# A change to a kernel

A Trainium2 kernel in raw Bass. Each change is traced through the code before it is run; then its result is given, and at the end why.

## The inputs

From the reference program:

~~~python
kernel_name = 'mk_decoder_postln_d1_seqx_r8_329ef3'
~~~

The reference program's inputs, by name, type and shape:

~~~text
x: float32 [4, 256, 256]
ctx_1024: float32 [4, 256, 128]
L0_attn_Wq: float32 [256, 256]
L0_attn_bq: float32 [256]
L0_attn_Wk: float32 [256, 256]
L0_attn_bk: float32 [256]
L0_attn_Wv: float32 [256, 256]
L0_attn_bv: float32 [256]
L0_attn_Wo: float32 [256, 256]
L0_attn_bo: float32 [256]
L0_attn_Wi: float32 [256, 1]
L0_attn_bi: float32 [1]
L0_xattn_in_proj_w: float32 [256, 128]
L0_xattn_conv_w: float32 [256, 4]
L0_xattn_conv_b: float32 [256]
L0_xattn_x_proj_w: float32 [40, 256]
L0_xattn_dt_proj_w: float32 [256, 8]
L0_xattn_dt_proj_b: float32 [256]
L0_xattn_A_log: float32 [256, 16]
L0_xattn_D: float32 [256]
L0_ffn_router_w: float32 [256, 8]
L0_ffn_router_b: float32 [8]
L0_ffn_expert_w: float32 [8, 256, 256]
L0_ffn_expert_b: float32 [8, 256]
L0_ffn_out_w: float32 [256, 256]
L0_ffn_out_b: float32 [256]
~~~

## The kernel

This version passes the check below. Parts that the changes do not touch are left out, as marked.

~~~python
from contextlib import ExitStack
import numpy as np
import concourse.bass as bass
from concourse import mybir
F32 = mybir.dt.float32
F32R = mybir.dt.float32r
BF16 = mybir.dt.bfloat16
ALU = mybir.AluOpType
ACT = mybir.ActivationFunctionType
AX = mybir.AxisListType
P = 128
B, S, H = 4, 256, 256
DC = 128
TOK = B * S
NT = TOK // P
HC = H // P
NH, HD = 16, 16
HPC = P // HD
TIDX = max(1, int(S * 0.2))
MINTOK = 32
SLOTS = 52
PAIRS = NH // 2
UNUSED = 12
SC = 2 * SLOTS
NS, TAPS, DR = 16, 4, 8
E = 8
HALF = TOK // 2
HT = NT // 2
NPAIR = NS // 2
ITER = 2 * NPAIR
EPS = 1e-5
LAG = 2
MOE0 = NPAIR + LAG + 2
PER_ITER = 2
DIRECT = MOE0
UNITS = HT * E // 2
TURN_AFTER = {17: 2, 20: 3, 22: 4, 25: 5, 29: 6}
PROJ_AFTER = {18: 2, 21: 3, 23: 4, 26: 5, 30: 6}
RESIDUAL_AFTER = {17: 2, 20: 3, 23: 4, 26: 5, 30: 6}
NORM_AFTER = {18: 2, 22: 3, 24: 4, 27: 5, 31: 6}
BIAS = 64
A_INP, A_CW, A_CB, A_XP, A_DTB, A_AL, A_D, A_END = np.cumsum([0, H, 2 * TAPS, 2, 2 * P, 2, 2 * NS, 2]).tolist()
C_ID, C_WI, C_BQ, C_BI, C_M8, C_IOTA, C_TRI, C_VM, C_VD, C_TR8, C_ON2, C_END = np.cumsum(
    [0, P, 2 * P, 2, 1, HPC, SLOTS, 2 * S, 2, 2, E * E, P]).tolist()
def decoder_layer(nc, ctxT, pkA, dtpT, pkC, xT, x, wq, wk, wv, wo, rows, headones, sel, bo, ob, ew, rw, ow, eb, rb, out):
    with ExitStack() as ctx:
        def sb(name, shape, dt=F32):
            return ctx.enter_context(nc.sbuf_tensor(name, shape, dt))
        def psum(name, shape):
            return ctx.enter_context(nc.psum_tensor(name, shape, F32))
        def sem(name):
            return ctx.enter_context(nc.semaphore(name))
        psS = psum("psS", [P, 4, 512])
        psB = psum("psB", [P, 512])
        psA = psum("psA", [P, 3, 512])
# ... lines 56 to 83 left out
        ident = c[:, C_ID:C_ID + P]
# ... lines 85 to 103 left out
        s_eb = du[BIAS:P, :, :].rearrange("p e t -> p (e t)")
        psm = sb("psm", [P, 2, 512])
        r1 = dtl = psm[:, :, :].rearrange("p e l -> p (e l)")
        impc = sb("impc", [P, NT])
        junk = sb("junk", [P, S])
# ... lines 109 to 117 left out
        QT = sb("QT", [P, HC, TOK])
# ... lines 119 to 121 left out
        Vbd = sb("Vbd", [SC, B * PAIRS, 2, HD + 1])
        mx = sb("mx", [P, NH])
        mTn = sb("mTn", [NH, P], F32R)
        Pm = sb("Pm", [P, PAIRS, SC])
        s_dtpT = Pm[:, 0:3, :].rearrange("p j s -> p (j s)")[:, 0:H]
        s_ho = Pm[0:NH, :, :].rearrange("p (m j) s -> p m (j s)", m=HC)
        PT = sb("PT", [SC, PAIRS, P])
        s_rows = PT[0:1, 0:4, :].rearrange("p (i j) t -> p i (j t)", i=2)
        rden = sb("rden", [P, NH])
        On = junk
        OT = sb("OT", [P, HC, P])
# ... lines 133 to 153 left out
        cT = OT
        names = ["ctxT", "pkA", "dtpT", "pkC", "xT", "x", "wq", "wk", "wv", "wo", "rows", "ho", "sel", "bo", "ob",
                 "rw", "rb", "ow", "eb"]
        L = {n: sem("ld_" + n) for n in names}
        inproj_mm, xc_ok, th_ok, u_ok, xdbl_mm = sem("inproj_mm"), sem("xc_ok"), sem("th_ok"), sem("u_ok"), sem("xdbl_mm")
        part1_ok, dtl_ok, rest_ok, part2_ok, bc_ok = (sem(n) for n in ("part1_ok", "dtl_ok", "rest_ok", "part2_ok", "bc_ok"))
        dt_mm, spm_ok, spe_ok, spl_ok, delta_ok, du_ok = (sem(n) for n in ("dt_mm", "spm_ok", "spe_ok", "spl_ok", "delta_ok", "du_ok"))
        aexp_ok, aneg_ok, diag_ok, prep_ok = (sem(n) for n in ("aexp_ok", "aneg_ok", "diag_ok", "prep_ok"))
        imp_mm, imp_ok, impc_mm, onehot_ok, qt_mm, qt_ok = (sem(n) for n in ("imp_mm", "imp_ok", "impc_mm", "onehot_ok", "qt_mm", "qt_ok"))
        xsel_mm, xs_ok, kt_mm, v_mm, bdk_ok, vbd_ok, ho_ok = (sem(n) for n in ("xsel_mm", "xs_ok", "kt_mm", "v_mm", "bdk_ok", "vbd_ok", "ho_ok"))
        score_mm, max_ok, mT_mm, mTn_ok, shift_mm, probs_ok, pT_mm, pT_ok, av_mm, on_ok, oT_mm, oT_ok, wo_mm = (
            sem(n) for n in ("score_mm", "max_ok", "mT_mm", "mTn_ok", "shift_mm", "probs_ok", "pT_mm", "pT_ok", "av_mm",
                             "on_ok", "oT_mm", "oT_ok", "wo_mm"))
        xb_ok, y1_ok, mv1_ok, rs1_ok, x1_ok, zt_ok, z_ok = (sem(n) for n in ("xb_ok", "y1_ok", "mv1_ok", "rs1_ok", "x1_ok", "zt_ok", "z_ok"))
        b_mm, bb_ok, c_mm, dA_ok, dBu_ok, scan_ok, prod_ok, sum_mm = (
            sem(n) for n in ("b_mm", "bb_ok", "c_mm", "dA_ok", "dBu_ok", "scan_ok", "prod_ok", "sum_mm"))
        ysum_ok, yg_ok, yT_mm, y2_ok, rs2_ok, x2_ok, x2T_mm, x2h_ok, x2l_ok, x2b_ok = (
            sem(n) for n in ("ysum_ok", "yg_ok", "yT_mm", "y2_ok", "rs2_ok", "x2_ok", "x2T_mm", "x2h_ok", "x2l_ok", "x2b_ok"))
        hi_ok, lo_ok, rt_mm, lg_ok, ls_ok, le_ok, gate_ok = (sem(n) for n in ("hi_ok", "lo_ok", "rt_mm", "lg_ok", "ls_ok", "le_ok", "gate_ok"))
        ex_mm, ge_ok, mix_ok, cT_mm, cT_ok, ow_mm, y3_ok, rs3_ok, fin_ok = (
            sem(n) for n in ("ex_mm", "ge_ok", "mix_ok", "cT_mm", "cT_ok", "ow_mm", "y3_ok", "rs3_ok", "fin_ok"))
        mv2_ok, mv3_ok, ewh_ok, ewl_ok, ebh_ok, ebl_ok, top_ok = (
            sem(n) for n in ("mv2_ok", "mv3_ok", "ewh_ok", "ewl_ok", "ebh_ok", "ebl_ok", "top_ok"))
        lgT_ok, lgt_mm, nm_ok, count_ok = (sem(n) for n in ("lgT_ok", "lgt_mm", "nm_ok", "count_ok"))
        stats_ok, stats2_ok, rden_ok = sem("stats_ok"), sem("stats2_ok"), sem("rden_ok")
        psm_ok = [sem(f"psm{e}_ok") for e in range(2)]
        ew_ld = [sem(f"ld_ew{q}") for q in range(4)]
        dve_step, pool_step, stored = sem("dve_step"), sem("pool_step"), sem("stored")
        X4 = [psS[:, 2 * e:2 * e + 2, :].rearrange("p n (b l) -> p (n b) l", b=2) for e in range(2)]
        yps = [psS[:, e, :] for e in range(2)]
        def turned(t):
            return (psA if t < HT else psS)[:, (t % HT) // 2, (t % 2) * H:(t % 2 + 1) * H]
        def pair_end(t):
            return t - t % 2 + 2
        def router_bank(hb):
            return psA[:, 2, :] if hb == 0 else psS[:, 2, :]
        def expert_bank(i):
            return psA[:, i % 2, :] if i < UNITS else (psS[:, 3, :], psA[:, 0, :], psA[:, 1, :], psS[:, 2, :])[i % 4]
# ... lines 192 to 195 left out
        def _(sp):
# ... lines 197 to 201 left out
            for dst, src, n in ((s_eb, eb, "eb"), (s_x[:], x, "x"), (s_wk[:], wk, "wk"), (s_wv[:], wv, "wv"),
                                (s_wo[:], wo, "wo")):
                sp.dma_start(dst, src).then_inc(L[n], 16)
            sp.wait_ge(qt_mm, 4)
# ... lines 206 to 211 left out
        def _(pe):
            def in_proj(e):
                for n in range(2):
                    mm = pe.matmul(psS[:, 2 * e + n, :], a[:, A_INP + e * P:A_INP + (e + 1) * P],
                                   s_ctxT[:, n * 512:(n + 1) * 512], start=True, stop=True)
                mm.then_inc(inproj_mm, 1)
            def importance(n):
                dst = psB[:, :] if n == 0 else psA[:, 0, :]
                for k in range(HC):
                    mm = pe.matmul(dst, c[:, C_WI + k * P:C_WI + (k + 1) * P], s_xT[:, k, n * 512:(n + 1) * 512],
                                   start=k == 0, stop=k == HC - 1)
                mm.then_inc(imp_mm, 1)
            def queries(i):
                m, n = i // 2, i % 2
                if i >= 2:
                    pe.wait_ge(qt_ok, i - 1)
                if i == 1:
                    pe.wait_ge(imp_ok, 2)
                for k in range(HC):
                    mm = pe.matmul(psA[:, 2 if n == 0 else 0, :], s_wq[:, k, m * P:(m + 1) * P],
                                   s_xT[:, k, n * 512:(n + 1) * 512], start=k == 0, stop=k == HC - 1)
                mm.then_inc(qt_mm, 1)
            def x_proj(e):
                pe.wait_ge(u_ok, e + 1)
                if e == 0:
                    pe.wait_ge(xc_ok, 1)
                for n in range(2):
                    mm = pe.matmul(psS[:, n, :], a[:, A_XP + e * P:A_XP + (e + 1) * P], u[:, e, n * 512:(n + 1) * 512],
                                   start=e == 0, stop=e == 1)
                    if e == 1:
                        mm.then_inc(xdbl_mm, 1)
            def delta_proj(e):
                for n in range(2):
                    bank = 2 + n if e == 0 else n
                    mm = pe.matmul(psS[:, bank, :], s_dtpT[32:32 + DR, e * P:(e + 1) * P],
                                   dtl[32:32 + DR, n * 512:(n + 1) * 512], start=True, stop=True)
                mm.then_inc(dt_mm, 1)
            def bcast_b(k, j):
                hb, n = k // NPAIR, 2 * (k % NPAIR) + j
                if 2 * k + j >= 1:
                    pe.wait_ge(bb_ok, 2 * k + j)
                pe.matmul(psB[:, :], s_sel[:, n, :], stack[:, hb * 512:(hb + 1) * 512],
                          start=True, stop=True).then_inc(b_mm, 1)
            def bcast_c(k):
                hb, p = k // NPAIR, k % NPAIR
                if k >= 1:
                    pe.wait_ge(prod_ok, 2 * k)
                for j in range(2):
                    mm = pe.matmul(psS[:, 2 + j, :], s_sel[:, NS + 2 * p + j, :], stack[:, hb * 512:(hb + 1) * 512],
                                   start=True, stop=True)
                mm.then_inc(c_mm, 1)
            def skip_sum(hb):
                for e in range(2):
                    if hb == 1:
                        pe.wait_ge(ysum_ok, e + 1)
                    pe.matmul(yps[e], diagD[:, e, :], u[:, e, hb * 512:(hb + 1) * 512], start=True, stop=False)
            def state_sum(k, e):
                pe.wait_ge(psm_ok[e], k + 1)
                pe.matmul(yps[e], ident, psm[:, e, :], start=False, stop=k % NPAIR == NPAIR - 1).then_inc(sum_mm, 1)
            def direct_sum(k):
                pe.wait_ge(prod_ok, 2 * k + 1)
                for j in range(2):
                    mm = pe.matmul(yps[0], ident, hs[:, 0, j * 512:(j + 1) * 512], start=False,
                                   stop=k % NPAIR == NPAIR - 1 and j == 1)
                mm.then_inc(sum_mm, 1)
            def scores(un):
                b, t = un // 2, un
                if un >= 1:
                    pe.wait_ge(pT_ok, un)
                for m in range(HC):
                    mm = pe.matmul(psA[:, m, 0:HPC * SLOTS], QT[:, m, t * P:(t + 1) * P],
                                   bdK[:, m * B + b, :, :], start=True, stop=True)
                mm.then_inc(score_mm, 1)
            def max_turn(un):
                pe.wait_ge(max_ok, un + 1)
                if un >= 2:
                    pe.wait_ge(oT_ok, un - 1)
                pe.transpose(psA[0:NH, 2, 0:P], mx[:, :], ident).then_inc(mT_mm, 1)
            def shift(un):
                pe.wait_ge(mTn_ok, un + 1)
                for m in range(HC):
                    mm = pe.matmul(psA[:, m, 0:HPC * SLOTS], mTn[:, :], ho_r[:, m, :], start=False, stop=True,
                                   skip_group_check=True)
                mm.then_inc(shift_mm, 1)
            def probs_turn(un):
                pe.wait_ge(probs_ok, un + 1)
                for j in range(PAIRS):
                    mm = pe.transpose(psA[0:SC, j // 4, (j % 4) * P:(j % 4 + 1) * P], Pm[:, j, :], ident)
                mm.then_inc(pT_mm, 1)
            def mix_values(un):
                pe.wait_ge(pT_ok, un + 1)
                if un >= 1:
                    pe.wait_ge(oT_ok, un)
                    pe.wait_ge(y1_ok, un)
                for j in range(PAIRS):
                    mm = pe.matmul(psA[:, 2, P + 34 * j:P + 34 * (j + 1)], PT[:, j, :],
                                   Vbd[:, (un // 2) * PAIRS + j, :, :], start=True, stop=True)
                mm.then_inc(av_mm, 1)
            def out_turn(un):
                pe.wait_ge(on_ok, un + 1)
                for m in range(HC):
                    mm = pe.transpose(psA[:, 2, m * P:(m + 1) * P], On[:, m * P:(m + 1) * P], ident)
                mm.then_inc(oT_mm, 1)
            def out_proj(un):
                pe.wait_ge(oT_ok, un + 1)
                for m in range(HC):
                    mm = pe.matmul(psA[:, 2, 256:512], OT[:, m, :], s_wo[:, m, :], start=m == 0, stop=m == HC - 1)
                mm.then_inc(wo_mm, 1)
# ... lines 320 to 330 left out
            for t in range(NT):
                mm = pe.transpose(psA[:, 1, t:t + 1], imp[0:1, t * P:(t + 1) * P], ident[0:1, 0:1])
            mm.then_inc(impc_mm, 1)
            queries(1)
# ... lines 335 to 343 left out
            pe.wait_ge(L["sel"], 16)
            bcast_b(0, 0)
            queries(3)
            bcast_b(0, 1)
            bcast_b(1, 0)
            bcast_b(1, 1)
            pe.wait_ge(onehot_ok, 1)
            pe.wait_ge(prep_ok, 1)
            pe.wait_ge(L["x"], 16)
            pe.wait_ge(qt_ok, 4)
            for k in range(HC):
                if k == 1:
                    pe.wait_ge(delta_ok, 1)
                    bcast_c(0)
                for b in range(B):
                    for q in range(2):
# ... lines 360 to 383 left out
            def values(b):
                dst = psA[0:SC, b // 2, (b % 2) * H:(b % 2 + 1) * H]
                for k in range(HC):
                    pe.matmul(dst, xs[:, k, b, :, :], s_wv[:, k, :], start=k == 0, stop=False)
                pe.matmul(dst, occ[:, b, :, :], s_rows[0:1, 1, :], start=False, stop=True).then_inc(v_mm, 1)
            values(0)
            def y_turns(hb):
                pe.wait_ge(yg_ok, 2 * (hb + 1))
                if hb == 0:
                    pe.wait_ge(pT_ok, NT)
                else:
                    pe.wait_ge(ysum_ok, 4)
                for t in range(hb * HT, (hb + 1) * HT):
                    b, q = t // 2, t % 2
                    for e in range(2):
                        mm = pe.transpose(turned(t)[:, e * P:(e + 1) * P],
                                          yg[:, e, (b % 2) * S + q * P:(b % 2) * S + (q + 1) * P], ident)
                    mm.then_inc(yT_mm, 1)
            def x2_turn(t):
                pe.wait_ge(x2_ok, t + 1)
                pe.wait_ge(y2_ok, pair_end(t))
                for m in range(HC):
                    mm = pe.transpose(turned(t)[:, m * P:(m + 1) * P], x2[:, t, m * P:(m + 1) * P], ident)
                mm.then_inc(x2T_mm, 1)
            def router(hb):
                if hb == 0:
                    pe.wait_ge(hi_ok, 1)
                    pe.wait_ge(lo_ok, 1)
                    pe.wait_ge(y1_ok, NT)
                else:
                    pe.wait_ge(prod_ok, 2 * ITER)
                pe.wait_ge(x2l_ok, HT * (hb + 1))
                i = 0
                for m in range(HC):
                    for xx in (x2h[hb], x2l[hb]):
                        for ww in (rw_hi, rw_lo):
                            i += 1
                            mm = pe.matmul(router_bank(hb)[0:E, :], ww[:, m, :], xx[:, :, m, :], start=i == 1, stop=i == 4 * HC)
                mm.then_inc(rt_mm, 1)
            def router_turn(hb):
                pe.wait_ge(lgT_ok, hb + 1)
                for t in range(HT):
                    mm = pe.transpose(router_bank(hb)[:, t * E:(t + 1) * E], lgT[:, t * P:(t + 1) * P], ident[0:E, 0:E])
                mm.then_inc(lgt_mm, 1)
            def expert_pair(i):
                t, q = i // (E // 2), i % (E // 2)
                if i == 0:
                    pe.wait_ge(ebl_ok, 1)
                    pe.wait_ge(x2l_ok, HT)
                elif 2 <= i < UNITS:
                    pe.wait_ge(ge_ok, i - 1)
                elif UNITS <= i < UNITS + 4:
                    pe.wait_ge(ge_ok, UNITS)
                    pe.wait_ge(prod_ok, 2 * ITER)
                    if i == UNITS + 3:
                        pe.wait_ge(lg_ok, 2)
                elif i >= UNITS + 4:
                    pe.wait_ge(ge_ok, i - 3)
                cols = slice(q * 512, (q + 1) * 512)
                dst = expert_bank(i)
                pe.matmul(dst, ones2r[:, :], eb_st[:, cols], start=True, stop=False)
                for m in range(HC):
                    pe.matmul(dst, x2h[t // HT][:, t % HT, m, :], ew_hi[:, m, cols], start=False, stop=False)
                    pe.matmul(dst, x2h[t // HT][:, t % HT, m, :], ew_lo[:, m, cols], start=False, stop=False)
                    mm = pe.matmul(dst, x2l[t // HT][:, t % HT, m, :], ew_hi[:, m, cols], start=False, stop=m == HC - 1)
                mm.then_inc(ex_mm, 1)
            def mixed_turn(t):
                pe.wait_ge(mix_ok, E * (t + 1))
                if t == 0:
                    pe.wait_ge(lg_ok, 1)
                if t >= 1:
                    pe.wait_ge(y3_ok, t)
                for m in range(HC):
                    mm = pe.transpose(psA[:, 2, m * P:(m + 1) * P], cmb[:, t % 2, m * P:(m + 1) * P], ident)
                mm.then_inc(cT_mm, 1)
            def mixed_proj(t):
                if t == 0:
                    pe.wait_ge(L["ow"], 16)
                pe.wait_ge(cT_ok, t + 1)
                if t >= 1:
                    pe.wait_ge(y3_ok, t)
                for m in range(HC):
                    mm = pe.matmul(psA[:, 2, H:2 * H], cT[:, m, :], s_ow[:, m, :], start=m == 0, stop=m == HC - 1)
                mm.then_inc(ow_mm, 1)
            for k in range(ITER):
                first, second = k - LAG, k - LAG - 1
                if first >= 2 and first < NT:
                    scores(first)
                if 1 <= k <= DIRECT:
                    state_sum(k - 1, 0)
                if first == 0:
                    pe.wait_ge(bdk_ok, 1)
                    pe.wait_ge(vbd_ok, 1)
                    pe.wait_ge(ho_ok, 1)
                if first in (0, 1):
                    scores(first)
                if 1 <= k < ITER - 2:
                    bcast_b(k + 2, 0)
                if 0 <= first < NT:
                    max_turn(first)
                if k >= 1:
                    state_sum(k - 1, 1)
                if k == 1:
                    values(1)
                if 0 <= first < NT:
                    shift(first)
                if 0 <= second < NT:
                    mix_values(second)
                if k >= MOE0:
                    expert_pair(PER_ITER * (k - MOE0))
                if k >= DIRECT:
                    direct_sum(k)
                if k == MOE0 - 1:
                    for t in range(HT):
                        x2_turn(t)
                if 1 <= k < ITER - 2:
                    bcast_b(k + 2, 1)
                if 0 <= first < NT:
                    probs_turn(first)
                if second == 0:
                    pe.wait_ge(L["wo"], 16)
                if 0 <= second < NT:
                    out_turn(second)
                    out_proj(second)
                if k == NPAIR:
                    skip_sum(1)
                if k == MOE0 - 2:
                    y_turns(0)
                if k == MOE0 + 3:
                    mixed_turn(0)
                if k >= MOE0:
                    expert_pair(PER_ITER * (k - MOE0) + 1)
                if k == 1:
                    values(2)
                if 1 <= k < ITER - 1:
                    bcast_c(k + 1)
                if k == 1:
                    values(3)
                if k == MOE0 + 3:
                    mixed_proj(0)
                if k == MOE0 - 1:
                    router(0)
                    router_turn(0)
            state_sum(ITER - 1, 1)
            expert_pair(8)
            expert_pair(9)
            y_turns(1)
            mixed_turn(1)
            expert_pair(10)
            mixed_proj(1)
            expert_pair(11)
            for t in range(HT, NT):
                x2_turn(t)
            expert_pair(12)
            expert_pair(13)
            router(1)
# ... lines 540 to 551 left out
        def _(act):
# ... lines 553 to 555 left out
            def exps(k, e):
                hb, p = k // NPAIR, k % NPAIR
                act.wait_ge(aneg_ok, 1)
                if k >= 1:
                    act.wait_ge(scan_ok, 2 * (k - 1) + e + 1)
                for j in range(2):
                    o = dA[:, e, j, :, 1:]
                    i = delta[:, e, hb * 512:(hb + 1) * 512].rearrange("p (b l) -> p b l", b=2)[:, :, 1:]
                    x_ = act.activation(o, i, ACT.Exp, scale=aneg[:, e * NS + 2 * p + j:e * NS + 2 * p + j + 1])
                x_.then_inc(dA_ok, 1)
            def copy_b(k, j):
                act.wait_ge(b_mm, 2 * k + j + 1)
                if k >= 2:
                    act.wait_ge(dBu_ok, 2 * (k - 1))
                act.copy(Bb[:, k % 2, j * 512:(j + 1) * 512], psB[:, :]).then_inc(bb_ok, 1)
            def weight_high(q):
                act.wait_ge(ew_ld[q], 16)
                act.copy(ew_hi[:, q // 2, (q % 2) * TOK:(q % 2 + 1) * TOK], ew_in[q]).then_inc(ewh_ok, 1)
            def bias_high():
                act.wait_ge(L["eb"], 16)
                act.copy(eb_st[:, :], s_eb).then_inc(ebh_ok, 1)
            def router_high():
                act.wait_ge(L["rw"], 16)
                act.copy(rw_hi[:, :, :], s_rw[:, :, :])
                act.copy(ones2r[:, :], ones2[:, :]).then_inc(hi_ok, 1)
# ... lines 581 to 588 left out
            def copy_q(i):
                m, n = i // 2, i % 2
                act.wait_ge(qt_mm, i + 1)
                act.activation(QT[:, m, n * 512:(n + 1) * 512], psA[:, 2 if n == 0 else 0, :], ACT.Identity,
                               bias=c[:, C_BQ + m:C_BQ + m + 1]).then_inc(qt_ok, 1)
# ... lines 594 to 635 left out
            for d in range(2):
                act.copy(xs[:, :, :, d, :], sel_in)
                act.copy(occ[:, :, d, :], psA[0:1, 0, 0:B * SLOTS].rearrange("p (b s) -> p b s", s=SLOTS)).then_inc(xs_ok, 1)
            def block_keys():
                act.wait_ge(kt_mm, 1)
                for h in range(HPC):
                    i = act.activation(bdK[:, :, h, :], psA[:, 2, 0:HC * B * SLOTS].rearrange("p (g s) -> p g s", s=SLOTS),
                                       ACT.Copy, scale=c[:, C_M8 + h:C_M8 + h + 1])
                i.then_inc(bdk_ok, 1)
            def norm1(t):
                act.wait_ge(nm_ok, t + 1)
                act.activation(x1[:, t, :], x1[:, t, :], ACT.Identity, scale=rs1[:, t:t + 1], bias=nm1[:, t:t + 1]
                               ).then_inc(x1_ok, 1)
            def copy_sums(hb):
                for e in range(2):
                    act.wait_ge(sum_mm, 2 * (NPAIR * (hb + 1) - 1) + e + 1)
                    if hb == 1:
                        act.wait_ge(yg_ok, e + 1)
                    act.copy(ysum[:, e, :], yps[e]).then_inc(ysum_ok, 1)
            def gate_tanh(t):
                act.wait_ge(x1_ok, t + 1)
                act.activation(zt[:, t, :], x1[:, t, :], ACT.Tanh, scale=0.5).then_inc(zt_ok, 1)
            def x2_high(t):
                act.wait_ge(x2T_mm, pair_end(t))
                act.copy(x2h[t // HT][:, t % HT, :, :].rearrange("p m t -> p (m t)"), turned(t)).then_inc(x2h_ok, 1)
            def copy_logits(hb):
                if hb == 0:
                    act.wait_ge(L["rb"], 16)
                else:
                    act.wait_ge(lgt_mm, 1)
                act.wait_ge(rt_mm, hb + 1)
                act.activation(lgT, router_bank(hb)[0:E, :], ACT.Identity, bias=s_rb[:, 0:1]).then_inc(lgT_ok, 1)
            def gate_exp(hb):
                act.wait_ge(ls_ok, hb + 1)
                act.activation(le[:, :, :], ls[:, :, :], ACT.Exp).then_inc(le_ok, 1)
            def gelu(i):
                act.wait_ge(ex_mm, i + 1)
                if i >= 4:
                    act.wait_ge(mix_ok, 2 * (i - 3))
                act.activation(ge[:, i % 4, :], expert_bank(i), ACT.Gelu_apprx_tanh).then_inc(ge_ok, 1)
            def copy_mixed(t):
                act.wait_ge(cT_mm, t + 1)
                if t >= 1:
                    act.wait_ge(ow_mm, t)
                act.copy(cT[:, :, :].rearrange("p m t -> p (m t)"), psA[:, 2, 0:H]).then_inc(cT_ok, 1)
            for k in range(ITER):
                first, second = k - LAG, k - LAG - 1
                if k + 1 < ITER:
                    exps(k + 1, 0)
                if 1 <= k < ITER - 2:
                    copy_b(k + 2, 0)
                if k + 1 < ITER:
                    exps(k + 1, 1)
                if k == 0:
                    copy_b(2, 0)
                if k == 1:
                    block_keys()
                if 0 <= first < NT:
                    act.wait_ge(mT_mm, first + 1)
                    if first >= 1:
                        act.wait_ge(shift_mm, first)
                    act.mul(mTn[:, :], psA[0:NH, 2, 0:P], -1.0).then_inc(mTn_ok, 1)
                if k == MOE0:
                    gate_exp(0)
                if k == MOE0 - 1:
                    for t in range(HT):
                        x2_high(t)
                if 0 <= first < NT:
                    act.wait_ge(shift_mm, first + 1)
                    if first >= 1:
                        act.wait_ge(pT_mm, first)
                    act.activation(Pm[:, :, :].rearrange("p (m j) s -> p m (j s)", m=HC), psA[:, 0:2, 0:HPC * SLOTS],
                                   ACT.Exp, scale=float(HD) ** -0.5).then_inc(probs_ok, 1)
                if k == NPAIR:
                    copy_sums(0)
                if k + 2 < ITER:
                    copy_b(k + 2, 1)
                if 0 <= first < NT:
# ... lines 714 to 716 left out
                    act.copy(PT[:, :, :].rearrange("p (m j) s -> p m (j s)", m=2), psA[0:SC, 0:2, :]).then_inc(pT_ok, 1)
                if 0 <= second < NT:
                    act.wait_ge(oT_mm, second + 1)
                    if second >= 1:
                        act.wait_ge(wo_mm, second)
                    act.copy(OT[:, :, :].rearrange("p m t -> p (m t)"), psA[:, 2, 0:256]).then_inc(oT_ok, 1)
                if 0 <= k - LAG - 2 < NT:
                    norm1(k - LAG - 2)
                    gate_tanh(k - LAG - 2)
                if k == MOE0 - 1:
                    copy_logits(0)
                if k == MOE0 + 3:
                    copy_mixed(0)
                if k == MOE0:
                    act.wait_ge(qt_mm, 4)
                if k >= MOE0:
                    for j in range(PER_ITER):
                        gelu(PER_ITER * (k - MOE0) + j)
            copy_sums(1)
            gelu(8)
# ... lines 737 to 754 left out
        def _(dve):
            steps = [0]
            def link(ins):
                steps[0] += 1
                ins.then_inc(dve_step, 1)
                dve.wait_ge(dve_step, steps[0])
            def conv(e):
                dve.wait_ge(inproj_mm, e + 1)
                o = xc[:, e, :].rearrange("p (b l) -> p b l", b=B)
                link(dve.tensor_scalar(o, X4[e], cwh[:, e * TAPS + 3:e * TAPS + 4], cwh[:, 2 * TAPS + e:2 * TAPS + e + 1],
                                       ALU.mult, ALU.add))
                for d in range(1, TAPS):
                    i = dve.scalar_tensor_tensor(o[:, :, d:], X4[e][:, :, :S - d],
                                                 cwh[:, e * TAPS + 3 - d:e * TAPS + 4 - d], o[:, :, d:], ALU.mult, ALU.add)
                    if d < TAPS - 1:
                        link(i)
                i.then_inc(xc_ok, 1)
            def silu(e):
                dve.wait_ge(th_ok, e + 1)
                dve.scalar_tensor_tensor(u[:, e, :], th[:, e, :], 1.0, xc[:, e, :], ALU.add, ALU.mult).then_inc(u_ok, 1)
# ... lines 775 to 787 left out
            def delta_in(e):
                return psS[:, 2 if e == 0 else 0:4 if e == 0 else 2, :].rearrange("p n l -> p (n l)")
# ... lines 790 to 805 left out
            def clamped(e):
                dve.wait_ge(dt_mm, e + 1)
                dve.tensor_scalar(spm[:, e, :], delta_in(e), a[:, A_DTB + e:A_DTB + e + 1], 40.0, ALU.add,
                                  ALU.min).then_inc(spm_ok, 1)
# ... lines 810 to 820 left out
            for e in range(2):
                i = dve.tensor_scalar(diagD[:, e, :], ident, a[:, A_D + e:A_D + e + 1], None, ALU.mult)
            i.then_inc(diag_ok, 1)
            link(dve.tensor_tensor(rank[:, :], gtc[:, :], eqc[:, :], ALU.add))
# ... lines 825 to 838 left out
            def block_values():
                dve.wait_ge(v_mm, B)
                for g in range(2):
                    dve.tensor_tensor(Vbd[:, g * 2 * PAIRS:(g + 1) * 2 * PAIRS, :, 0:HD],
                                      psA[0:SC, g, :].rearrange("p (g h d) -> p g h d", h=2, d=HD),
                                      c[0:SC, C_VM:C_VM + 2].unsqueeze(1).unsqueeze(3).to_broadcast([SC, 2 * PAIRS, 2, HD]),
                                      ALU.mult)
                dve.tensor_copy(Vbd[:, :, :, HD:HD + 1],
                                c[0:SC, C_VD:C_VD + 2].unsqueeze(1).unsqueeze(3).to_broadcast([SC, B * PAIRS, 2, 1])
                                ).then_inc(vbd_ok, 1)
            def scan(k, e):
                dve.wait_ge(dA_ok, 2 * k + e + 1)
                dve.wait_ge(dBu_ok, 2 * k + e + 1)
                if k >= 1 and (e == 1 or k <= DIRECT):
                    dve.wait_ge(psm_ok[e], k)
                if k > DIRECT and e == 0:
                    dve.wait_ge(sum_mm, 2 * k - 1)
                dve.tensor_tensor_scan(hs[:, e, :], dA[:, e, :, :, :].rearrange("p j b l -> p (j b l)"), dBu[:, e, :],
                                       0.0, ALU.mult, ALU.add).then_inc(scan_ok, 1)
            def times_c(k, e):
                dve.wait_ge(c_mm, k + 1)
                dve.wait_ge(scan_ok, 2 * k + e + 1)
                dve.tensor_tensor(hs[:, e, :], hs[:, e, :], cps.rearrange("p n l -> p (n l)"), ALU.mult).then_inc(prod_ok, 1)
            def add_pair(k):
                dve.wait_ge(prod_ok, 2 * k + 1)
                if k >= 1:
                    dve.wait_ge(sum_mm, 2 * (k - 1) + 1)
                dve.tensor_tensor(psm[:, 0, :], hs[:, 0, 0:512], hs[:, 0, 512:1024], ALU.add).then_inc(psm_ok[0], 1)
            def score_max(un):
                dve.wait_ge(score_mm, un + 1)
                if un >= 1:
                    dve.wait_ge(mT_mm, un)
                dve.tensor_reduce(mx[:, :].rearrange("p (m h) -> p m h", m=HC),
                                  psA[:, 0:2, 0:HPC * SLOTS].rearrange("p m (h s) -> p m h s", s=SLOTS), AX.X, ALU.max
                                  ).then_inc(max_ok, 1)
            def attention_sums(un):
                dve.wait_ge(av_mm, un + 1)
                if un >= 1:
                    dve.wait_ge(oT_mm, un)
                if un + 1 < NT:
                    dve.wait_ge(mTn_ok, un + 2)
                o = psA[:, 2, P:P + NH * (HD + 1)].rearrange("p (h d) -> p h d", d=HD + 1)
                dve.reciprocal(rden[:, :].unsqueeze(2), o[:, :, HD:HD + 1]).then_inc(rden_ok, 1)
            def normalise(un):
                dve.wait_ge(rden_ok, un + 1)
                o = psA[:, 2, P:P + NH * (HD + 1)].rearrange("p (h d) -> p h d", d=HD + 1)
                dve.tensor_tensor(On[:, :].rearrange("p (h d) -> p h d", d=HD), o[:, :, 0:HD],
                                  rden[:, :].unsqueeze(2).to_broadcast([P, NH, HD]), ALU.mult).then_inc(on_ok, 1)
            def moments(y, mv, done):
                link(dve.bn_stats(st[:, :], y))
                dve.bn_aggr(mv, st[:, :]).then_inc(done, 1)
            def residual1(t):
                dve.wait_ge(wo_mm, t + 1)
                dve.wait_ge(xb_ok, t + 1)
                dve.tensor_tensor(x1[:, t, :], psA[:, 2, 256:512], xb[:, t, :], ALU.add).then_inc(y1_ok, 1)
            def stats1(t):
                dve.wait_ge(y1_ok, t + 1)
                dve.bn_stats(st[:, :], x1[:, t, :]).then_inc(stats_ok, 1)
            def moments1(t):
                dve.wait_ge(stats_ok, t + 1)
                dve.bn_aggr(mv1[:, t, :], st[:, :]).then_inc(mv1_ok, 1)
            def gate_z(t):
                dve.wait_ge(zt_ok, t + 1)
                dve.scalar_tensor_tensor(zt[:, t, :], zt[:, t, :], 1.0, x1[:, t, :], ALU.add, ALU.mult).then_inc(z_ok, 1)
            def gated(hb, e):
                dve.wait_ge(ysum_ok, 2 * hb + e + 1)
                dve.wait_ge(z_ok, 4 * (hb + 1))
                if hb == 1:
                    dve.wait_ge(yT_mm, HT)
                dve.scalar_tensor_tensor(yg[:, e, :].rearrange("p (b l) -> p b l", b=2),
                                         ysum[:, e, :].rearrange("p (b l) -> p b l", b=2), 0.5,
                                         zt[:, :, :].rearrange("p (b e) l -> p b e l", e=2)[:, 2 * hb:2 * hb + 2, e, :],
                                         ALU.mult, ALU.mult).then_inc(yg_ok, 1)
            def residuals2(hb):
                tiles = range(hb * HT, (hb + 1) * HT)
                for t in tiles:
                    dve.wait_ge(yT_mm, pair_end(t))
                    dve.tensor_tensor(x2[:, t, :], turned(t), x1[:, t, :], ALU.add).then_inc(y2_ok, 1)
                for t in tiles:
                    dve.wait_ge(y2_ok, t + 1)
                    dve.bn_stats(st2[:, t % HT, :], x2[:, t, :]).then_inc(stats2_ok, 1)
                for t in tiles:
                    dve.wait_ge(stats2_ok, t + 1)
                    dve.bn_aggr(mv2[:, t, :], st2[:, t % HT, :]).then_inc(mv2_ok, 1)
            def norm2(t):
                dve.wait_ge(rs2_ok, t + 1)
                dve.tensor_scalar(x2[:, t, :], x2[:, t, :], mv2[:, t, 0:1], rs2[:, t:t + 1], ALU.subtract,
                                  ALU.mult).then_inc(x2_ok, 1)
            def x2_low(t):
                dve.wait_ge(x2h_ok, pair_end(t))
                dve.tensor_tensor(x2l[t // HT][:, t % HT, :, :].rearrange("p m t -> p (m t)"), turned(t),
                                  x2h[t // HT][:, t % HT, :, :].rearrange("p m t -> p (m t)").bitcast(F32), ALU.subtract
                                  ).then_inc(x2l_ok, 1)
# ... lines 932 to 947 left out
            def gate_weights(hb):
                dve.wait_ge(le_ok, hb + 1)
                dve.wait_ge(top_ok, hb + 1)
                link(dve.tensor_tensor(le[:, :, :], le[:, :, :], rk8[:, :, :], ALU.mult))
                link(dve.tensor_reduce(gs[:, :], le[:, :, :], AX.X, ALU.add))
                link(dve.reciprocal(gr[:, :], gs[:, :]))
                link(dve.tensor_tensor(gates[:, hb * HT:(hb + 1) * HT, :], le[:, :, :],
                                       gr[:, :].unsqueeze(2).to_broadcast([P, HT, E]), ALU.mult))
            def mix_part(i, h):
                t, q = i // (E // 2), i % (E // 2)
                o, x_ = cmb[:, t % 2, :], 2 * q + h
                if x_ == 0 and t >= 2:
                    dve.wait_ge(cT_mm, t - 1)
                if h == 0:
# ... lines 962 to 969 left out
            def mix(i):
                mix_part(i, 0)
                mix_part(i, 1)
            def residual3(t):
                dve.wait_ge(ow_mm, t + 1)
                dve.wait_ge(x2b_ok, t // HT + 1)
                dve.tensor_tensor(y3[:, t % 2, :], psA[:, 2, H:2 * H], x2b[:, t, :], ALU.add).then_inc(y3_ok, 1)
                dve.wait_ge(y3_ok, t + 1)
                moments(y3[:, t % 2, :], mv3[:, t, :], mv3_ok)
            def norm3(t):
                dve.wait_ge(rs3_ok, t + 1)
                dve.tensor_scalar(fin[:, t, :], y3[:, t % 2, :], mv3[:, t, 0:1], rs3[:, t:t + 1], ALU.subtract,
                                  ALU.mult).then_inc(fin_ok, 1)
            for k in range(ITER):
                first, second = k - LAG, k - LAG - 1
                scan(k, 0)
                scan(k, 1)
                if 0 <= k - LAG - 2 < NT:
                    residual1(k - LAG - 2)
                if first == 0:
                    block_values()
                if 2 <= first < NT:
                    score_max(first)
                if 0 <= k - LAG - 2 < NT:
                    stats1(k - LAG - 2)
                if k == MOE0 - 1:
                    for t in range(HT):
                        norm2(t)
                times_c(k, 0)
                if 0 <= k - LAG - 2 < NT:
                    moments1(k - LAG - 2)
                if k > MOE0:
                    mix_part(PER_ITER * (k - MOE0 - 1), 0)
                times_c(k, 1)
                if first in (0, 1):
                    score_max(first)
                if k == MOE0:
                    gate_ranks(0)
                if k > MOE0:
                    mix_part(PER_ITER * (k - MOE0 - 1), 1)
                    mix(PER_ITER * (k - MOE0 - 1) + 1)
                if k < DIRECT:
                    add_pair(k)
                if 0 <= second < NT:
                    attention_sums(second)
                if 0 <= k - LAG - 3 < NT:
                    gate_z(k - LAG - 3)
                if 0 <= second < NT:
                    normalise(second)
                if k == NPAIR:
                    gated(0, 0)
                    gated(0, 1)
                if k == MOE0 - 2:
                    residuals2(0)
                if k == MOE0 - 1:
                    for t in range(HT):
                        x2_low(t)
                if k == MOE0:
                    gate_weights(0)
            mix(6)
# ... lines 1030 to 1060 left out
        def _(pool):
            steps = [0]
            def link(ins):
                steps[0] += 1
                ins.then_inc(pool_step, 1)
                pool.wait_ge(pool_step, steps[0])
            def rstd(mv, ve, rs, t, done, ready, n=1):
                pool.wait_ge(ready, t + n)
                link(pool.tensor_scalar(ve[:, t:t + n], mv[:, t:t + n, 1], EPS, 1.0, ALU.add, ALU.mult))
                pool.tensor_tensor(rs[:, t:t + n], ve[:, t:t + n], mhalf[:, t:t + n], ALU.pow).then_inc(done, n)
            def add_bias(hb):
                pool.wait_ge(x2_ok, HT * (hb + 1))
                pool.wait_ge(L["ob"], 16)
                pool.tensor_tensor(x2b[:, hb * HT:(hb + 1) * HT, :], x2[:, hb * HT:(hb + 1) * HT, :],
                                   s_ob[:, :].unsqueeze(1).to_broadcast([P, HT, H]), ALU.add).then_inc(x2b_ok, 1)
            def add_pair(k):
                pool.wait_ge(prod_ok, 2 * k + 2)
                if k >= 1:
                    pool.wait_ge(sum_mm, 2 * k)
                pool.tensor_tensor(psm[:, 1, :], hs[:, 1, 0:512], hs[:, 1, 512:1024], ALU.add).then_inc(psm_ok[1], 1)
            for e in range(2):
                pool.memset(dA[:, e, :, :, 0:1], 0.0)
            pool.memset(mhalf[:, :], -0.5)
            pool.memset(onescol[:, :], 1.0).then_inc(prep_ok, 1)
            pool.wait_ge(prep_ok, 1)
            for q in range(4):
                pool.wait_ge(ewh_ok, q + 1)
                part = slice((q % 2) * TOK, (q % 2 + 1) * TOK)
                pool.tensor_tensor(ew_lo[:, q // 2, part], ew_in[q], ew_hi[:, q // 2, part].bitcast(F32),
                                   ALU.subtract).then_inc(ewl_ok, 1)
            pool.wait_ge(ebh_ok, 1)
# ... lines 1092 to 1096 left out
            pool.wait_ge(L["bo"], 16)
            for k in range(ITER):
                hb = k // NPAIR
                for e in range(2):
                    pool.wait_ge(du_ok, e + 1)
                    pool.wait_ge(bb_ok, 2 * k + 2)
                    if k >= 1:
                        pool.wait_ge(scan_ok, 2 * (k - 1) + e + 1)
                    pool.tensor_tensor(dBu[:, e, :].rearrange("p (j l) -> p j l", j=2),
                                       Bb[:, k % 2, :].rearrange("p (j l) -> p j l", j=2),
                                       du[:, e, hb * 512:(hb + 1) * 512].unsqueeze(1).to_broadcast([P, 2, 512]),
                                       ALU.mult).then_inc(dBu_ok, 1)
                    if e == 1 and 0 <= k - LAG - 3 < NT:
                        t = k - LAG - 3
                        rstd(mv1, ve1, rs1, t, rs1_ok, mv1_ok)
                        pool.wait_ge(rs1_ok, t + 1)
# ... lines 1113 to 1116 left out
                if 1 <= k <= NT:
                    pool.wait_ge(xsel_mm, 1)
                    pool.tensor_tensor(xb[:, k - 1, :], s_x[:, k - 1, :], s_bo[:, :], ALU.add).then_inc(xb_ok, 1)
                if k == MOE0 - 1:
                    rstd(mv2, ve2, rs2, 0, rs2_ok, mv2_ok, HT)
                if k == MOE0 + 1:
                    add_bias(0)
            add_pair(ITER - 1)
            rstd(mv3, ve3, rs3, 0, rs3_ok, mv3_ok)
            rstd(mv2, ve2, rs2, HT, rs2_ok, mv2_ok, HT)
# ... lines 1127 to 1129 left out
def constants():
# ... lines 1131 to 1140 left out
    ones2[[BIAS, BIAS + 32]] = 1
    headones = np.zeros((NH, HC, HPC, SLOTS), np.float32)
    for h in range(NH):
        headones[h, h // HPC, h % HPC] = 1
    sel = np.zeros((P, 2 * NS, P), np.float32)
    for r in range(2 * NS):
        for first in (0, 64, 96):
            sel[first + r, r] = 1
    return np.eye(P, dtype=np.float32), mask8, iota, tri, own, own * weight[:, None], tri8, ones2, headones.reshape(NH, HC, -1), sel
def chunked(w):
    return np.ascontiguousarray(w.reshape(2, P, -1).transpose(1, 0, 2))
def kernel(**inputs):
# ... lines 1153 to 1156 left out
    at, xa, ff = ({k[len(p):]: v for k, v in g.items() if k.startswith(p)} for p in ("L0_attn_", "L0_xattn_", "L0_ffn_"))
    ident, mask8, iota, tri, own, weight, tri8, ones2, headones, sel = constants()
    x = g["x"].reshape(TOK, H)
    def flat(v):
        return chunked(v).reshape(P, -1)
# ... lines 1162 to 1182 left out
    for name, v in arrays.items():
        v = np.ascontiguousarray(v)
        feed["in_" + name] = v
        args.append(nc.dram_tensor("in_" + name, v.shape, mybir.dt.from_np(v.dtype), kind="ExternalInput").ap())
    out = nc.dram_tensor("out", (B, S, H), F32, kind="ExternalOutput").ap()
# ... lines 1188 to 1191 left out
~~~

## The check

Each version is built for the chip and then run in the instruction-level simulator with its race detector on. The run must end, and the outputs must be finite and agree with the reference within bounds. A version can fail by a data race, a semaphore race, a deadlock, NaN or inf, wrong values, a read of memory that it has not written, or a refusal by the build. The simulator fills memory that was never written with NaN and refuses most reads of bytes that still belong to an earlier tile.

## Change 1, to the kernel above

~~~diff
--- before.py
+++ after.py
@@ -165,8 +165,9 @@
             sem(n) for n in ("score_mm", "max_ok", "mT_mm", "mTn_ok", "shift_mm", "probs_ok", "pT_mm", "pT_ok", "av_mm",
                              "on_ok", "oT_mm", "oT_ok", "wo_mm"))
         xb_ok, y1_ok, mv1_ok, rs1_ok, x1_ok, zt_ok, z_ok = (sem(n) for n in ("xb_ok", "y1_ok", "mv1_ok", "rs1_ok", "x1_ok", "zt_ok", "z_ok"))
-        b_mm, bb_ok, c_mm, dA_ok, dBu_ok, scan_ok, prod_ok, sum_mm = (
-            sem(n) for n in ("b_mm", "bb_ok", "c_mm", "dA_ok", "dBu_ok", "scan_ok", "prod_ok", "sum_mm"))
+        b_mm, bb_ok, c_mm, dA_ok, dBu_ok, scan_ok, prod_ok = (
+            sem(n) for n in ("b_mm", "bb_ok", "c_mm", "dA_ok", "dBu_ok", "scan_ok", "prod_ok"))
+        sum_mm = [sem(f"sum{e}_mm") for e in range(2)]
         ysum_ok, yg_ok, yT_mm, y2_ok, rs2_ok, x2_ok, x2T_mm, x2h_ok, x2l_ok, x2b_ok = (
             sem(n) for n in ("ysum_ok", "yg_ok", "yT_mm", "y2_ok", "rs2_ok", "x2_ok", "x2T_mm", "x2h_ok", "x2l_ok", "x2b_ok"))
         hi_ok, lo_ok, rt_mm, lg_ok, ls_ok, le_ok, gate_ok = (sem(n) for n in ("hi_ok", "lo_ok", "rt_mm", "lg_ok", "ls_ok", "le_ok", "gate_ok"))
@@ -267,13 +268,13 @@
                     pe.matmul(yps[e], diagD[:, e, :], u[:, e, hb * 512:(hb + 1) * 512], start=True, stop=False)
             def state_sum(k, e):
                 pe.wait_ge(psm_ok[e], k + 1)
-                pe.matmul(yps[e], ident, psm[:, e, :], start=False, stop=k % NPAIR == NPAIR - 1).then_inc(sum_mm, 1)
+                pe.matmul(yps[e], ident, psm[:, e, :], start=False, stop=k % NPAIR == NPAIR - 1).then_inc(sum_mm[e], 1)
             def direct_sum(k):
                 pe.wait_ge(prod_ok, 2 * k + 1)
                 for j in range(2):
                     mm = pe.matmul(yps[0], ident, hs[:, 0, j * 512:(j + 1) * 512], start=False,
                                    stop=k % NPAIR == NPAIR - 1 and j == 1)
-                mm.then_inc(sum_mm, 1)
+                mm.then_inc(sum_mm[0], 1)
             def scores(un):
                 b, t = un // 2, un
                 if un >= 1:
@@ -466,29 +467,31 @@
                     mm = pe.matmul(psA[:, 2, H:2 * H], cT[:, m, :], s_ow[:, m, :], start=m == 0, stop=m == HC - 1)
                 mm.then_inc(ow_mm, 1)
             for k in range(ITER):
-                first, second = k - LAG, k - LAG - 1
-                if first >= 2 and first < NT:
-                    scores(first)
-                if 1 <= k <= DIRECT:
-                    state_sum(k - 1, 0)
+                first, second, last = k - LAG, k - LAG - 1, k - LAG - 2
+                if 1 <= k < ITER - 2:
+                    bcast_b(k + 2, 0)
+                if last == 0:
+                    pe.wait_ge(L["wo"], 16)
+                if 0 <= last < NT:
+                    out_proj(last)
                 if first == 0:
                     pe.wait_ge(bdk_ok, 1)
                     pe.wait_ge(vbd_ok, 1)
                     pe.wait_ge(ho_ok, 1)
                 if first in (0, 1):
                     scores(first)
-                if 1 <= k < ITER - 2:
-                    bcast_b(k + 2, 0)
                 if 0 <= first < NT:
                     max_turn(first)
-                if k >= 1:
-                    state_sum(k - 1, 1)
+                if 1 <= k <= DIRECT:
+                    state_sum(k - 1, 0)
                 if k == 1:
                     values(1)
                 if 0 <= first < NT:
                     shift(first)
                 if 0 <= second < NT:
                     mix_values(second)
+                if 1 <= k < ITER - 2:
+                    bcast_b(k + 2, 1)
                 if k >= MOE0:
                     expert_pair(PER_ITER * (k - MOE0))
                 if k >= DIRECT:
@@ -496,17 +499,18 @@
                 if k == MOE0 - 1:
                     for t in range(HT):
                         x2_turn(t)
-                if 1 <= k < ITER - 2:
-                    bcast_b(k + 2, 1)
                 if 0 <= first < NT:
                     probs_turn(first)
-                if second == 0:
-                    pe.wait_ge(L["wo"], 16)
                 if 0 <= second < NT:
                     out_turn(second)
-                    out_proj(second)
+                if 1 <= k < ITER - 1:
+                    bcast_c(k + 1)
                 if k == NPAIR:
                     skip_sum(1)
+                if k < MOE0:
+                    state_sum(k, 1)
+                if 2 <= first + 1 < NT:
+                    scores(first + 1)
                 if k == MOE0 - 2:
                     y_turns(0)
                 if k == MOE0 + 3:
@@ -515,16 +519,14 @@
                     expert_pair(PER_ITER * (k - MOE0) + 1)
                 if k == 1:
                     values(2)
-                if 1 <= k < ITER - 1:
-                    bcast_c(k + 1)
-                if k == 1:
                     values(3)
                 if k == MOE0 + 3:
                     mixed_proj(0)
                 if k == MOE0 - 1:
                     router(0)
                     router_turn(0)
-            state_sum(ITER - 1, 1)
+                if k >= MOE0:
+                    state_sum(k, 1)
             expert_pair(8)
             expert_pair(9)
             y_turns(1)
@@ -648,7 +650,7 @@
                                ).then_inc(x1_ok, 1)
             def copy_sums(hb):
                 for e in range(2):
-                    act.wait_ge(sum_mm, 2 * (NPAIR * (hb + 1) - 1) + e + 1)
+                    act.wait_ge(sum_mm[e], NPAIR * (hb + 1))
                     if hb == 1:
                         act.wait_ge(yg_ok, e + 1)
                     act.copy(ysum[:, e, :], yps[e]).then_inc(ysum_ok, 1)
@@ -668,6 +670,11 @@
             def gate_exp(hb):
                 act.wait_ge(ls_ok, hb + 1)
                 act.activation(le[:, :, :], ls[:, :, :], ACT.Exp).then_inc(le_ok, 1)
+            def negate_max(un):
+                act.wait_ge(mT_mm, un + 1)
+                if un >= 1:
+                    act.wait_ge(shift_mm, un)
+                act.mul(mTn[:, :], psA[0:NH, 2, 0:P], -1.0).then_inc(mTn_ok, 1)
             def gelu(i):
                 act.wait_ge(ex_mm, i + 1)
                 if i >= 4:
@@ -684,17 +691,16 @@
                     exps(k + 1, 0)
                 if 1 <= k < ITER - 2:
                     copy_b(k + 2, 0)
+                if k == 1:
+                    block_keys()
+                if 0 <= first < NT and first not in (0, 1):
+                    negate_max(first)
                 if k + 1 < ITER:
                     exps(k + 1, 1)
                 if k == 0:
                     copy_b(2, 0)
-                if k == 1:
-                    block_keys()
-                if 0 <= first < NT:
-                    act.wait_ge(mT_mm, first + 1)
-                    if first >= 1:
-                        act.wait_ge(shift_mm, first)
-                    act.mul(mTn[:, :], psA[0:NH, 2, 0:P], -1.0).then_inc(mTn_ok, 1)
+                if first in (0, 1):
+                    negate_max(first)
                 if k == MOE0:
                     gate_exp(0)
                 if k == MOE0 - 1:
@@ -852,7 +858,7 @@
                 if k >= 1 and (e == 1 or k <= DIRECT):
                     dve.wait_ge(psm_ok[e], k)
                 if k > DIRECT and e == 0:
-                    dve.wait_ge(sum_mm, 2 * k - 1)
+                    dve.wait_ge(sum_mm[0], k)
                 dve.tensor_tensor_scan(hs[:, e, :], dA[:, e, :, :, :].rearrange("p j b l -> p (j b l)"), dBu[:, e, :],
                                        0.0, ALU.mult, ALU.add).then_inc(scan_ok, 1)
             def times_c(k, e):
@@ -862,7 +868,7 @@
             def add_pair(k):
                 dve.wait_ge(prod_ok, 2 * k + 1)
                 if k >= 1:
-                    dve.wait_ge(sum_mm, 2 * (k - 1) + 1)
+                    dve.wait_ge(sum_mm[0], k)
                 dve.tensor_tensor(psm[:, 0, :], hs[:, 0, 0:512], hs[:, 0, 512:1024], ALU.add).then_inc(psm_ok[0], 1)
             def score_max(un):
                 dve.wait_ge(score_mm, un + 1)
@@ -984,17 +990,16 @@
                 first, second = k - LAG, k - LAG - 1
                 scan(k, 0)
                 scan(k, 1)
-                if 0 <= k - LAG - 2 < NT:
-                    residual1(k - LAG - 2)
                 if first == 0:
                     block_values()
                 if 2 <= first < NT:
                     score_max(first)
-                if 0 <= k - LAG - 2 < NT:
-                    stats1(k - LAG - 2)
                 if k == MOE0 - 1:
                     for t in range(HT):
                         norm2(t)
+                if 0 <= k - LAG - 2 < NT:
+                    residual1(k - LAG - 2)
+                    stats1(k - LAG - 2)
                 times_c(k, 0)
                 if 0 <= k - LAG - 2 < NT:
                     moments1(k - LAG - 2)
@@ -1010,10 +1015,10 @@
                     mix(PER_ITER * (k - MOE0 - 1) + 1)
                 if k < DIRECT:
                     add_pair(k)
+                if 0 <= k - LAG - 3 < NT:
+                    gate_z(k - LAG - 3)
                 if 0 <= second < NT:
                     attention_sums(second)
-                if 0 <= k - LAG - 3 < NT:
-                    gate_z(k - LAG - 3)
                 if 0 <= second < NT:
                     normalise(second)
                 if k == NPAIR:
@@ -1076,7 +1081,7 @@
             def add_pair(k):
                 pool.wait_ge(prod_ok, 2 * k + 2)
                 if k >= 1:
-                    pool.wait_ge(sum_mm, 2 * k)
+                    pool.wait_ge(sum_mm[1], k)
                 pool.tensor_tensor(psm[:, 1, :], hs[:, 1, 0:512], hs[:, 1, 512:1024], ALU.add).then_inc(psm_ok[1], 1)
             for e in range(2):
                 pool.memset(dA[:, e, :, :, 0:1], 0.0)
~~~

### Trace

1. The diff, in order.
   - Semaphores: `sum_mm` becomes two, `sum_mm[0]` and `sum_mm[1]`. `state_sum` increments its own and `direct_sum` increments `[0]`.
   - PE loop: `bcast_b(k+2,0)` goes first. `out_proj` moves one trip later (`last = k-4`), to the head of the trip (psA bank 2, columns 256:512). `state_sum(k-1,0)` follows `max_turn`. `bcast_b(k+2,1)` and `bcast_c` move earlier. `state_sum(k,1)` runs in trip k. `scores(first+1)` moves to the end of the trip before.
   - ACT: `copy_sums` takes a wait per half. `negate_max` is a helper, placed before `exps(k+1,1)` for first >= 2. `block_keys` moves up.
   - DVE: waits on `sum_mm[0]`. `residual1` and `stats1` move behind `score_max` and `norm2`. `gate_z` moves before `attention_sums`.
   - Pool: `add_pair` waits on `sum_mm[1]`.
   - Constants: NPAIR 8, ITER 16, MOE0 = DIRECT = 12, NT 8, LAG 2.

2. Do the new counts match?
   - `[0]`: `state_sum(0..11,0)` gives 12 and `direct_sum(12..15)` gives 4, total 16.
   - `[1]`: `state_sum(0..15,1)` gives 16.
   - `copy_sums(0)` waits for 8 on each and `copy_sums(1)` for 16.
   - `scan(13,0)` waits for `[0]` >= 13, met by `direct_sum(12)`.
   - DVE `add_pair(k)` waits for k, met by `state_sum(k-1,0)` in PE trip k. Pool's wait for k is met by `state_sum(k-1,1)`.
   - Each semaphore has one incrementing engine. This closes for the printed users.

3. Does the accumulation order in yps survive trip 8? `state_sum(7,1)` is in trip 7 and `state_sum(7,0)` in trip 8 ahead of `skip_sum(1)`. `skip_sum(1)` waits `ysum_ok` and stands before `state_sum(8,1)`. The start=True matmul cannot wipe a live sum.

4. Can `state_sum(k,1)` in trip k deadlock?
   - It needs Pool `add_pair(k)`, which needs `prod_ok` 2k+2 from `times_c(k,1)`.
   - `times_c(k,1)` needs `c_mm` k+1, from `bcast_c(k)` in PE trip k-1.
   - The Pool lines that call `add_pair` inside the loop are left out. The dBu work of Pool trip k+1 needs `bb_ok` 2k+4, whose broadcasts are issued by PE trip k-1, and `scan_ok` up to 2k+2.
   - Nothing later on PE trip k is required by the printed lines.

5. Moved broadcasts.
   - `bcast_b(k+2,0)` waits `bb_ok` 2k+4, `copy_b(k+1,1)` of ACT trip k-1. `bcast_b(k+2,1)` waits 2k+5, `copy_b(k+2,0)`, near the head of ACT trip k.
   - `bcast_c(k+1)` waits `prod_ok` 2k+2, so DVE has finished reading psS banks 2 and 3.
   - psB has one writer and a waiting reader. These close.

6. Early `scores`. `scores(2)` at the end of trip 3 waits `pT_ok` 2, the copy of PT(1) in ACT trip 3, so banks 0 and 1 are free. The last is `scores(7)` in trip 8. `y_turns(0)` in trip 10 waits `pT_ok` 8. Scores 0 and 1 keep `vbd_ok`, `bdk_ok` and `ho_ok`. This closes.

7. ACT order. `negate_max(2)` in trip 4 waits `mT_mm` 3, from `max_turn(2)`, which waits `max_ok` 3 from DVE. DVE before `score_max(2)` needs dA(4), produced in ACT trip 3. There is no cycle with `exps(5,1)` standing behind. `gate_z(k-5)` waits `zt_ok` from ACT trip k-1, which waits Pool trip k's mean work, and neither needs `attention_sums(k-3)`.

8. Later `out_proj`, trip 4. `out_turn(0)` is in trip 3, and ACT copies OT and raises `oT_ok` to 1. `out_proj(0)` waits for that and writes bank 2. `mix_values(1)` keeps `wait_ge(y1_ok, 1)`, so the overlapping columns 256:400 wait for `residual1(0)`. ACT's OT(1) copy waits `wo_mm` 1. The bytes are ordered.

9. Bank 2 has another writer between these two: `max_turn(first)`, `pe.transpose(psA[0:NH, 2, 0:P], mx[:, :], ident)`. Is `residual1(first-2)`, which reads `psA[:, 2, 256:512]`, ordered with it?
   - Waits of `max_turn(2)`: `max_ok` 3, and `oT_ok` 1.
   - Before the change DVE issued `residual1(0)` ahead of `score_max(2)`. On the strict FIFO of the Vector queue, `max_ok` 3 then came after that read.
   - After the change trip 4 on DVE reads: `scan`, `scan`, `score_max(2)`, `residual1(0)`, `stats1(0)`. So `max_ok` 3 fires before `residual1(0)` begins.
   - `residual1(0)` waits only `wo_mm` 1 and `xb_ok` 1. `out_proj(0)` stands before `max_turn(2)` on PE, so `wo_mm` may long be 1.

10. Does another line close it? `y1_ok` is waited for by PE only in `mix_values(un)` for `un` >= 1, the first of which, `mix_values(1)`, comes after `max_turn(2)` and `shift(2)`, and by `router(0)`. `oT_ok` comes from ACT and says nothing of DVE's `residual1(0)`. `residual1` has no wait on `mT_mm` or `mTn_ok`. In the other direction, `attention_sums(un)` does wait `mTn_ok` un+2, but `residual1` has no such line. So once `score_max(2)` ends, PE writes partitions 0:16 of bank 2 and DVE reads all partitions of bank 2 with nothing between them.

11. The bytes are disjoint (columns 0:128 against 256:512), so is this a fault? The Trainium skill's PSUM page says any two different engines on one bank and 32-partition quadrant at once collide, even at disjoint columns, and PSUM must be guarded by bank and quadrant. Both accesses cover quadrant 0. The neighbouring code guards disjoint columns the same way: `mixed_turn(t)` (0:256) waits `y3_ok` t for `residual3` (256:512).

12. A second pair in the same place: ACT `negate_max(2)` reads `psA[0:NH, 2, 0:P]` after `mT_mm` 3, while `residual1(0)` may still be reading. The same page counts reads against reads. The pattern recurs for k = 4..9. In trips 10 and 11 no `max_turn` exists, and `router(0)` waits `y1_ok` 8.

13. Remaining places.
   - `norm2` before `residual1(7)` in trip 11 needs rs2 from Pool, fed by `residuals2(0)` in trip 10, so no cycle arises.
   - `values(2)` and `values(3)` now follow each other and write psA bank 1 on PE alone, with `block_values` waiting `v_mm` 4.
   - `stats1` still waits `y1_ok`.
   - No new operand form appears.

14. Weighing. Counts, accumulation and queue order hold on the printed lines. The open fault is bank 2 of psA from trip 4: `max_turn(2)` and `negate_max(2)` against `residual1(0)`, whose old ordering came solely from the DVE program order that the diff reversed. Both become ready at the end of `score_max(2)`, so overlap is likely. The doubt is whether the detector counts disjoint columns of one bank. The forecast is a PSUM bank conflict reported as a data race.

Verdict before the run: it fails with a data race (chance of passing: 20 in 100).

### Result

The version failed with a data race.

~~~text
PsumBankConflict: PSUM bank conflict (core 0): PE WRITE(psA) and the earlier DVE READ(psA) both use PSUM bank 7, partitions 0-31, and nothing orders them: the earlier instruction is DVE instruction #87 and engine PE is only synchronized with DVE instructions through #86.
Prior Instruction I-1834 : DVE TensorTensor wait:S[xb_ok]>=1 out=[dt.float32@th_set:[[2048, 128], [1, 256]]] in=[dt.float32@psA_set+1280:[[1536, 128], [1, 256]], dt.float32@s_x_set:[[2048, 128], [1, 256]]] op=AluOpType.add  update:S[y1_ok]++1
Current Instruction I-301 :  PE Matmult wait:S[oT_ok]>=1 out=[dt.float32@psA_set+1024:[[1536, 16], [1, 128]]] in=[dt.float32@s_pkC_set:[[1155, 128], [1, 128]], dt.float32@mx_set:[[16, 128], [1, 16]]] start_tensor_calc=True stop_tensor_calc=True is_transpose=True tile_size=(128, 32) tile_position=(0, 0)  update:S[mT_mm]++1
~~~

## Trying a fix

Steps 9 to 11 found this fault: I-1834 is `residual1(0)` (`xb_ok` >= 1, DVE #87) and I-301 is `max_turn(2)` (`oT_ok` >= 1), in psA bank 2, PSUM bank 7; PE knows DVE through #86. Waiting there for `y1_ok` also covers step 12 and keeps the new DVE order.

~~~diff
--- before.py
+++ after.py
@@ -288,4 +288,5 @@
                 if un >= 2:
                     pe.wait_ge(oT_ok, un - 1)
+                    pe.wait_ge(y1_ok, un - 1)
                 pe.transpose(psA[0:NH, 2, 0:P], mx[:, :], ident).then_inc(mT_mm, 1)
             def shift(un):
~~~

`y1_ok` reaches `un - 1` with `residual1(un - 2)`, whose `out_proj(un - 2)` stands before `max_turn(un)` on PE. `negate_max(un)` follows through `mT_mm`. On DVE only the scans and `score_max(un)` precede that read in the trip, and none needs this transpose, so no cycle appears. The count stays within eight for `un` 2 to 7. The remaining risk is a second fault in the other moves, such as `state_sum(k, 1)` against left-out lines. Chance of passing: 85 in 100.

The patched version passed the check.

The pass confirms that the wait orders `residual1(un - 2)` before `max_turn(un)`, and that the feared second fault did not appear; the patched version was not run on a chip. It cures the fault and keeps the change's DVE order. It gives up the overlap of that read with the transpose and `negate_max(un)`. Moving `residual1` back ahead of `score_max` should also mend it by the printed code; that was not run.

## Why change 1 failed

The rule is that two engines may not use one PSUM bank and 32-partition quadrant unordered, disjoint columns included, as the Trainium skill's page "PSUM — Partial Sum Buffer" states. Before the change, `residual1` stood ahead of `score_max` on DVE, so PE's wait for `max_ok` also covered the read. A chip is exposed too: such overlap raises `PSUM_COLLISION` and mostly gives the reader wrong data. Whether the two overlap in time here was not run.

The trace in hindsight. The forecast was right, and by the real cause: step 9 decided it, and steps 10 and 11 ruled out a closing wait and the defence of disjoint columns. The result settles step 14's doubt: the checker does count disjoint columns of one bank. Step 12's second pair is not in the message; in the patched version it is ordered through `mT_mm`. Step 4 rested partly on the unprinted Pool calls of `add_pair`, and step 7 on unprinted Pool lines. The first run stopped at the conflict and settled neither; the patched version keeps those orders and ran to its end without deadlock or race.

To carry over. When an instruction moves past another on the same engine, list every remote wait met by the one it crosses, and check whether that wait was also guarding the moved access. For two engines in PSUM, compare by bank and 32-partition quadrant, not by columns.
